# A change to a kernel

A Trainium2 kernel in raw Bass. Each change is traced through the code before it is run; then its result is given, and at the end why.

## The inputs

From the reference program:

~~~python
kernel_name = 'mk_gnn_resnorm_d2_gnn_r8_73b5a0'
~~~

The reference program's inputs, by name, type and shape:

~~~text
x: float32 [12500, 128]
src: int32 [200000]
dst: int32 [200000]
L0_gnn_W_heads: float32 [8, 128, 64]
L0_gnn_a_heads: float32 [8, 128]
L0_gnn_gamma_h: float32 [8, 64]
L0_gnn_beta_h: float32 [8, 64]
L0_gnn_W_out: float32 [512, 128]
L0_gnn_a_out: float32 [256]
L0_gnn_gamma_o: float32 [128]
L0_gnn_beta_o: float32 [128]
L0_gnn_W_res: float32 [128, 128]
L0_gnn_b_res: float32 [128]
L1_gnn_Wl0: float32 [128, 128]
L1_gnn_Wr0: float32 [128, 128]
L1_gnn_b0: float32 [128]
L1_gnn_g0: float32 [128]
L1_gnn_be0: float32 [128]
L1_gnn_rm0: float32 [128]
L1_gnn_rv0: float32 [128]
L1_gnn_Wl1: float32 [128, 128]
L1_gnn_Wr1: float32 [128, 128]
L1_gnn_b1: float32 [128]
L1_gnn_g1: float32 [128]
L1_gnn_be1: float32 [128]
L1_gnn_rm1: float32 [128]
L1_gnn_rv1: float32 [128]
~~~

## The kernel

This version passes the check below. Parts that the changes do not touch are left out, as marked.

~~~python
from contextlib import ExitStack
import numpy as np
import concourse.bass as bass
from concourse import mybir
F32 = mybir.dt.float32
I32 = mybir.dt.int32
I16 = mybir.dt.int16
BF16 = mybir.dt.bfloat16
ALU = mybir.AluOpType
ACT = mybir.ActivationFunctionType
AX = mybir.AxisListType.X
ds = bass.ds
N = 12500
E = 200000
D = 128
H = 8
DH = 64
NP_ = 125
NT = N // NP_
TC = 4
CH = TC * NP_
NC = N // CH
EP = 125
ET = E // EP
TH = 8
# ... lines 26 to 28 left out
WIN = 22
NS = 5
SN = N // NS
NV = NS + 1
WHOLE = NS
SW = SN + WIN
NW = N + WIN
HP = H // 2
# ... lines 37 to 41 left out
SLOPE = 0.2
BN_EPS = 1e-5
LN_EPS = 1e-5
DEN_EPS = 1e-10
TINY = 1.2e-38
BIG = 1e30
class Links:
    def __init__(self, eng, sem, base=0):
        self.eng, self.sem, self.base, self.k = eng, sem, base, 0
    def __call__(self, ins):
        self.k += 1
        ins.then_inc(self.sem, 1)
        self.eng.wait_ge(self.sem, self.base + self.k)
def by_chunk(eng, *stages):
    with eng.Fori(0, NC // 2) as i:
        for stage in stages:
            for u in range(2):
                stage(i * 2, u)
    for stage in stages[:len(stages) * (NC % 2)]:
        stage(NC - 1, 0)
def gnn_kernel(nc, x, src_t, dst_t, dst, W_heads, a_heads, gamma_h, beta_h, W_out, a_out, gamma_o, beta_o,
               W_res, b_res, Wl0, Wr0, b0, g0, be0, rm0, rv0, Wl1, Wr1, b1, g1, be1, rm1, rv1, out):
    ctx = ExitStack()
    with ctx:
        def sb(name, shape, dt=F32):
            return ctx.enter_context(nc.sbuf_tensor(name, shape, dt))
        def psb(name, shape):
            return ctx.enter_context(nc.psum_tensor(name, shape, F32))
        def part(buf, p, at, *dims):
            n = int(np.prod(dims))
            names = "abc"[:len(dims)]
            v = buf[0:p, at:at + n]
            if len(dims) == 1:
                return v
            return v.rearrange(f"p ({' '.join(names)}) -> p {' '.join(names)}", **dict(zip(names, dims)))
        def sem(name):
            return ctx.enter_context(nc.semaphore(name))
        def dram(name, shape, dt=F32):
            return nc.dram_tensor(name, shape, dt).ap()
        t_gat0 = dram("t_gat0", (N, ROW0))
        t_gat1 = dram("t_gat1", (N, ROW1))
        t_sage0 = dram("t_sage0", (N, D))
# ... lines 84 to 97 stand in the diff
        basef = sb("basef", [EP, NV, NPAIR], I16)
        basei = acc[0:EP, 2048:2048 + NV * NPAIR].bitcast(I32)
# ... lines 100 to 115 left out
        smax = sb("smax", [EP, TH, H])
# ... lines 117 to 120 left out
        ident = sb("ident", [128, 128])
        identb = sb("identb", [128, 128], BF16)
# ... lines 123 to 129 stand in the diff
        wa = sb("wa", [128, 2 * H])
        prod = acc[:, 0:HP * D]
        woa = sb("woa", [128, HP, D + 2])
        wob = part(acc, 128, 16768, HP, D + 2)
# ... lines 134 to 142 left out
        brow = sb("brow", [1, D + 2])
        bres = sb("bres", [1, D])
        w_a = sb("w_a", [128, D])
        w_b = sb("w_b", [128, D])
        stg = sb("stg", [128, 2, CH])
        vrow = stg[:, :, :].rearrange("p u n -> p (u n)")[:, 0:5 * D].rearrange("p (i n) -> p i n", i=5)
# ... lines 149 to 157 stand in the diff
        nres = part(acc, NP_, 5120, NT, K0)
        nw3 = acc[0:NP_, 7168:7168 + NT * 3 * K0 // 2].bitcast(BF16).rearrange("p (t k) -> p t k", t=NT)
# ... lines 160 to 172 left out
        xt = part(acc, NP_, 12544, 2, TC, D)
        ht = part(acc, NP_, 12544 + 2 * TC * D, 2, TC, D)
        zt = part(acc, NP_, 12544 + 4 * TC * D, 2, TC, D)
        rowb = part(acc, NP_, 12544 + 4 * TC * D, 2, TC, ROW0)
# ... lines 177 to 189 stand in the diff
        cst = sem("cst")
        cst_l = sem("cst_l")
        alone = sem("alone")
        phase = sem("phase")
        sp_in = sem("sp_in")
# ... lines 195 to 203 left out
        mx_diag = sem("mx_diag")
        mx_bc = sem("mx_bc")
# ... lines 206 to 212 stand in the diff
        idx_in = [sem(f"idx_in{i}") for i in range(2)]
        rows_in = [sem(f"rows_in{i}") for i in range(2)]
# ... lines 215 to 228 left out
        fl_ps = sem("fl_ps")
        fl_sb = sem("fl_sb")
# ... lines 231 to 246 stand in the diff
        ENGINES = 5
        def phase_end(eng, k):
            eng.drain().then_inc(phase, 1)
            eng.wait_ge(phase, ENGINES * k)
        def node_ranges(eng, spec, run, after=None):
# ... lines 252 to 278 left out
        def value(eng, reg, most=MAX_HALVES):
# ... lines 280 to 309 left out
            def store(e, u):
                eng.wait_ge(S["row"], e + (u + 1 + primed))
                eng.dma_start(rows_of(table, e + u), src[:, u, :, 0:width]).then_inc(S[f"out{u}"], 16)
            def stored(e, u):
                eng.wait_ge(S[f"out{u}"], e * 8 + 16)
                eng.sem_inc(S["stored"], 1)
            by_chunk(eng, store, stored)
        @block.gpsimd
        def _(eng):
# ... lines 319 to 322 left out
            eng.memset(ones[:, :], 1.0).then_inc(cst, 1)
            eng.memset(zeros[:, :], 0.0).then_inc(cst, 1)
            link(eng.memset(ident[:, :], 0.0))
            link(eng.memset(sel[:, :, :], 0.0))
            eng.affine_select(out=ident[:, :], in_=ident[:, :], compare_op=ALU.not_equal, fill=1.0, base=0,
# ... lines 328 to 335 stand in the diff
                     allow_small_or_imprecise_dtypes=True).then_inc(cst, 1)
            eng.iota(pidx[:, 1:2], pattern=[[0, 1]], base=SB, channel_multiplier=-1,
                     allow_small_or_imprecise_dtypes=True).then_inc(cst, 1)
            eng.sem_inc(adx_ready, 2)
            eng.sem_inc(sums_ps, 2 * PAIRS)
            eng.sem_inc(sums_used, 2 * PAIRS)
            eng.sem_inc(rhs_ready, PAIRS)
# ... lines 343 to 349 stand in the diff
            pool_store(eng, n_x, 0, rowb, t_gat0, ROW0)
            phase_end(eng, 2)
# ... lines 352 to 371 left out
        def sp_pass(eng, spec, regs, bases):
# ... lines 373 to 377 left out
            def run(s0, v, lo, hi, w0):
# ... lines 379 to 402 left out
                for half in range(2):
# ... lines 404 to 411 stand in the diff
                    eng.dma_start(y1_d[p, :, ds(s * SN + ck * CH, CH)], stg[:, u, :]).then_inc(fl_out[u], 16)
                    for k in ([i - 1] if i else []) + ([i] if i == NCHUNK - 1 else []):
                        eng.wait_ge(fl_out[k % 2], s * (16 * NCHUNK // 2) + 16 * (k // 2 + 1))
                        eng.sem_inc(fl_free, 1)
            node_ranges(eng, spec, run, after)
        def sp_node(eng, S, first, second=None):
            def load(e, u):
                eng.wait_ge(S["stored"], e + (u + 1))
                eng.dma_start(xt[:, u, :, :], rows_of(first, e + u)).then_inc(S[f"in{u}"], 16)
                if second is not None:
                    eng.dma_start(ht[:, u, :, :], rows_of(second, e + u)).then_inc(S[f"in{u}"], 16)
            by_chunk(eng, load)
        def chunk(src, at):
            return src[:, :, ds(at, CH)].rearrange("c p n -> p c n")
        @block.sync
        def _(eng):
# ... lines 428 to 433 left out
            def load(dst_, src_, **kw):
                eng.dma_start(dst_, src_, **kw).then_inc(sp_in, 16)
                n_in[0] += 1
            def store(dst_, src_):
                eng.dma_start(dst_, src_).then_inc(sp_out, 16)
                n_out[0] += 1
# ... lines 440 to 460 left out
            eng.wait_ge(sp_in, 16 * n_in[0])
            phase_end(eng, 1)
# ... lines 463 to 505 stand in the diff
            phase_end(eng, 8)
            sp_pass(eng, S0, regs, bases)
            phase_end(eng, 9)
            def sage_weights(Wl, Wr, vectors):
# ... lines 510 to 513 left out
                eng.wait_ge(sp_in, 16 * n_in[0])
# ... lines 515 to 522 left out
            sp_node(eng, n_fin[2], t_sage0, t_sage1)
# ... lines 524 to 530 stand in the diff
            def front(blk, half, first):
                f = count(eng, nf, MAX_HALVES)
                eng.wait_ge(oht_ps, f)
                eng.activation(oht[:, :, :], p_oht[0:3 * WIN, :, 0:EP], ACT.Copy).then_inc(oht_sb, 1)
            def main(blk, half, next_front):
                m = count(eng, nm, MAX_HALVES)
                eng.wait_ge(exp_arg, m)
                eng.activation(wgt[:, half, :, 0:h], s_d[:, :, 0:h], ACT.Exp).then_inc(wgt_ready, 1)
                next_front()
            def after(s):
                for i in range(NCHUNK):
                    u = i % 2
                    eng.wait_ge(fl_ps, s * NCHUNK + (i + 1))
# ... lines 544 to 558 stand in the diff
                cols = acc[:, ds((e + u) * CH, CH)]
                if affine:
                    ins = eng.activation(aT[:, u, :], cols, ACT.Identity, bias=shf[:, 0:1], scale=scl[:, 0:1])
                else:
                    ins = eng.activation(aT[:, u, :], cols, ACT.Copy)
                ins.then_inc(S["acp"], 1)
                eng.wait_ge(S["xps"], e + (u + 1))
                eng.activation(xT[:, u, :], psc[:, u, 0:CH], ACT.Copy).then_inc(S["xsb"], 1)
# ... lines 567 to 574 left out
        def _(eng):
            nf, nm, nxt = (eng.alloc_register(f"{n}_act") for n in ("nf", "nm", "nxt"))
            eng.reg_mov(nf, 0)
# ... lines 578 to 617 stand in the diff
            phase_end(eng, 11)
# ... lines 619 to 624 left out
        def pe_pass(eng, spec, regs):
# ... lines 626 to 685 left out
            def run(s0, v, lo, hi, w0):
# ... lines 687 to 691 left out
                for q in range(PAIRS):
# ... lines 693 to 704 stand in the diff
                eng.wait_ge(S["xsb"], e + (u + 1))
                for t in range(TC):
# ... lines 707 to 713 stand in the diff
                eng.wait_ge(S["xsb"], e + (u + 3))
# ... lines 715 to 722 stand in the diff
        @block.tensor
        def _(eng):
# ... lines 725 to 728 left out
            eng.wait_ge(cst, 8)
            eng.wait_ge(cand_ready, 1)
            eng.transpose(p_den[0:NCAND, 0:SB], cand[:, :], ident[0:SB, 0:SB]).then_inc(cand_t, 1)
            eng.wait_ge(lh_col, 1)
            eng.matmul(p_adx[0:1, 0:NCAND], ccol[:, 0:1], ident[0:NCAND, 0:NCAND], start=True, stop=True).then_inc(lh_row, 1)
            phase_end(eng, 1)
# ... lines 735 to 759 stand in the diff
                last = eng.matmul(p_den[0:1, 0:D + 2], shf[:, p:p + 1], woa[:, p, :], start=(p == 0), stop=(p == HP - 1))
# ... lines 761 to 768 stand in the diff
                    for p in range(HP):
# ... lines 770 to 807 stand in the diff
                self.eng, self.sem, self.reg, self.k = eng, sem_, reg, 0
                self.base = eng.snap(reg, min_val=0, max_val=16 * MAX_HALVES)
            def __call__(self, ins):
                self.k += 1
                ins.then_inc(self.sem, 1)
                self.eng.wait_ge(self.sem, self.base + self.k)
            def end(self):
                self.eng.reg_add(self.reg, self.reg, self.k)
        def dve_pass(eng, spec, regs, bases):
# ... lines 817 to 821 left out
            def run(s0, v, lo, hi, w0):
# ... lines 823 to 883 left out
                def add_sums(half, before=None):
                    kk = count(eng, nk, MAX_HALVES)
                    link = DynLinks(eng, dve_w, nl)
                    for q in range(PAIRS):
                        if before:
                            before(q)
                        at = eng.snap(bases[q], min_val=0, max_val=spec["cols"])
# ... lines 891 to 897 stand in the diff
                        link(eng.tensor_tensor(a, a, sums(q, h).rearrange("p (h j) -> p h j", h=h), ALU.add))
                        eng.sem_inc(sums_used, 1)
# ... lines 900 to 907 left out
            def after(s):
# ... lines 909 to 911 left out
                eng.sem_inc(rng_done, 1)
                for i in range(NCHUNK):
                    p, ck = i % HP, i // HP
# ... lines 915 to 922 stand in the diff
        def _(eng):
            regs = [eng.alloc_register(f"{n}_dve") for n in ("nb", "nf", "nm", "nk", "nxt", "nl")]
            bases = [eng.alloc_register(f"base_dve{q}") for q in range(PAIRS)]
            for r in regs:
# ... lines 927 to 946 stand in the diff
                    link(eng.tensor_copy(nw3[:, :, r * k:(r + 1) * k], rest))
                    if r < 2:
                        link(tt(nres[:, :, 0:k], rest, nw3[:, :, r * k:(r + 1) * k], ALU.subtract))
                        rest = nres[:, :, 0:k]
                eng.sem_inc(win_ready, 1)
# ... lines 952 to 1009 left out
            def score_rows(e, u):
                eng.wait_ge(S[f"in{u}"], e * 8 + 16)
                eng.tensor_copy(rowb[:, u, :, 0:D], xt[:, u, :, :])
                eng.wait_ge(S["mps"], e + (u + 3))
                sc = psa[0:NP_, u, 0:TC * 2 * H].rearrange("p (t k) -> p t k", t=TC)
                eng.tensor_copy(rowb[:, u, :, D:D + H], sc[:, :, 0:H]).then_inc(S["row"], 1)
# ... lines 1016 to 1052 stand in the diff
            def inverse_sqrt(out_, var, eps, k):
                link(ts(out_, var, eps, None, ALU.add))
                eng.sem_inc(sqrt_arg, 1)
# ... lines 1056 to 1067 left out
            eng.sem_inc(bn_ready, 1)
            eng.wait_ge(bias_ps, 1)
# ... lines 1070 to 1084 stand in the diff
            link(eng.memset(smax[:, :, :], -BIG))
            link(eng.memset(s1col[:, :], float(N)))
# ... lines 1087 to 1094 stand in the diff
                cols = acc[:, ds((e + u) * CH, CH)]
# ... lines 1096 to 1114 stand in the diff
                    own(last)
                    eng.sem_inc(alone, 1)
                    for t in range(TC):
                        last = eng.bn_aggr(lnmv[:, u, t, :], lnst[:, u, t, :])
                    own(last)
                    own(ts(lnr[:, u, :], lnmv[:, u, :, 1], LN_EPS, None, ALU.add))
                    eng.sem_inc(S["var"], 1)
                def scale(e, u):
                    own = Links(eng, S["own_b"], (e + u) * 2)
                    eng.wait_ge(S["std"], e + (u + 1))
                    own(eng.reciprocal(lnr[:, u, :], lnr[:, u, :]))
                    for t in range(TC):
                        z = zt[:, u, t, :]
                        last = ts(z, z, lnmv[:, u, t, 0:1], lnr[:, u, t:t + 1], ALU.subtract, ALU.mult)
# ... lines 1129 to 1156 stand in the diff
                inverse_sqrt(rv_, rv_, BN_EPS, k)
                link(tt(g_, g_, rv_, ALU.mult))
                link(tt(w_a[:, :], w_a[:, :], g_, ALU.mult))
                link(tt(w_b[:, :], w_b[:, :], g_, ALU.mult))
# ... lines 1161 to 1187 stand in the diff
    from concourse.bass_utils import run_bass_kernel_spmd
    def by_tile(a):
# ... lines 1190 to 1211 left out
~~~

## The check

Each version is built for the chip and then run in the instruction-level simulator with its race detector on. The run must end, and the outputs must be finite and agree with the reference within bounds. A version can fail by a data race, a semaphore race, a deadlock, NaN or inf, wrong values, a read of memory that it has not written, or a refusal by the build. The simulator fills memory that was never written with NaN and refuses most reads of bytes that still belong to an earlier tile.

## Change 1, to the kernel above

~~~diff
--- before.py
+++ after.py
@@ -84,14 +84,14 @@
         t_sage1 = dram("t_sage1", (N, D))
         win0_d = dram("win0_d", (3, NW, K0), BF16)
         win1_d = dram("win1_d", (3, NW, K1), BF16)
-        dsc0_d = dram("dsc0_d", (H, N))
-        dsc1_d = dram("dsc1_d", (1, N))
-        den0_d = dram("den0_d", (H, N))
+        bnd0_d = dram("bnd0_d", (NP_, NT * H))
+        bnd1_d = dram("bnd1_d", (NP_, NT))
         y1_d = dram("y1_d", (HP, D, N))
         base_d = dram("base_d", (NV, NPAIR), I32)
         baser_d = dram("baser_d", (NV, NPAIR), I32)
         acc = sb("acc", [128, H * SW])
-        den = sb("den", [H, NW])
+        den = sb("den", [3 * H, NW])
+        recT = den[:, :].bitcast(BF16)
         acc8 = acc[:, :].rearrange("p (h n) -> p h n", h=H)
         dstf = sb("dstf", [EP, ET], I16)
         dsti = acc[0:EP, 0:ET].bitcast(I32)
@@ -123,7 +123,10 @@
         iota_w = sb("iota_w", [EP, WIN])
         ones = sb("ones", [128, CH])
         zeros = sb("zeros", [128, 128])
-        sel = sb("sel", [H, HP, 128])
+        sel = part(acc, 3 * H, 17800, HP, 128)
+        selb = sb("selb", [3 * H, HP, 128], BF16)
+        onesb = sb("onesb", [3, 128], BF16)
+        rcnt = sb("rcnt", [NP_, NT])
         w_sb = acc[:, 14400:14400 + H * DH].rearrange("p (h j) -> p h j", h=H)
         wz = sb("wz", [128, H, 128])
         a_bc = acc[:, 16384:16384 + 2 * H * DH].rearrange("p (h j) -> p h j", h=H)
@@ -149,9 +152,7 @@
         col1 = sb("col1", [128, 2 * H])
         amax = sb("amax", [128, H])
         a8 = sb("a8", [H, 1])
-        m8 = sb("m8", [H, 1])
         t8 = sb("t8", [H, H])
-        big8 = sb("big8", [H, 128])
         nsc = part(acc, NP_, 0, NT, 2 * H)
         nwin = part(acc, NP_, 2048, NT, K0)
         nlr = part(acc, NP_, 4096, NT, H)
@@ -177,13 +178,17 @@
         xT = part(acc, 128, 16768, 2, CH)
         aT = part(acc, 128, 16768 + 2 * CH, 2, CH)
         y1 = part(acc, 128, 8192, 2, HP, CH)
-        d8, q8, e8, r8 = (part(acc, H, 12544 + 2 * CH * i, 2, CH) for i in range(4))
+        dslot = part(acc, H, 12544, 2, CH)
+        bnode, dnode, rest = (part(acc, NP_, at, NT * H) for at in (13600, 18488, 15700))
+        rparts = acc[0:NP_, 17288:17288 + NT * 3 * H // 2].bitcast(BF16).rearrange("p (t k) -> p t k", t=NT)
+        rslot = acc[0:NP_, 16600:16600 + TC * 3 * H].bitcast(BF16).rearrange("p (u t k) -> p u t k", u=2, t=TC)
         lnst = sb("lnst", [NP_, 2, TC, 6])
         lnmv = sb("lnmv", [NP_, 2, TC, 2])
         lnr = sb("lnr", [NP_, 2, TC])
         psa = psb("psa", [128, 4, 512])
         psc = psb("psc", [128, 4, 512])
         p_oht = psc[:, 0, :].bitcast(BF16).rearrange("p (t n) -> p t n", t=TH)
+        p_turn = [psc[:, u, :].bitcast(BF16).rearrange("p (t n) -> p t n", t=2 * TC) for u in range(2)]
         p_adx = psc[:, 1, :]
         p_den = psc[:, 2, :]
         p_dens = (psc[:, 2, :], psc[:, 3, :])
@@ -206,7 +211,6 @@
         win_ready = sem("win_ready")
         sqrt_arg = sem("sqrt_arg")
         sqrt_done = sem("sqrt_done")
-        m_ready = sem("m_ready")
         bn_ready = sem("bn_ready")
         bias_ps = sem("bias_ps")
         bias_sb = sem("bias_sb")
@@ -231,16 +235,15 @@
         fl_out = [sem(f"fl_out{i}") for i in range(2)]
         fl_free = sem("fl_free")
         rng_done = sem("rng_done")
-        den_out = sem("den_out")
         def phase_sems(name, plain, primed=()):
             S = {k: sem(f"{name}_{k}") for k in tuple(plain) + tuple(primed)}
             S["primed"] = [S[k] for k in primed]
             return S
-        n_x = phase_sems("n_x", ("in0", "in1", "xps", "row", "out0", "out1"), ("xsb", "mps", "msb", "asb", "stored"))
-        n_bn = phase_sems("n_bn", ("in0", "in1", "add", "bound", "expd", "rec", "bc", "row", "stat", "own", "out0", "out1"))
-        n_msg = phase_sems("n_msg", ("in0", "in1", "out0", "out1"), ("mps", "row", "msb", "dsb", "used", "stored"))
-        n_gn = phase_sems("n_gn", ("in0", "in1", "add", "bound", "expd", "rec", "bc", "own"), ("row",))
-        n_c = [phase_sems(f"n_c{k}", ("rec", "bc", "own")) for k in range(2)]
+        n_x = phase_sems("n_x", ("in0", "in1", "xps", "row", "out0", "out1"), ("xsb", "mps", "msb", "stored"))
+        n_bn = phase_sems("n_bn", ("in0", "in1", "bc"), ("row", "stat"))
+        n_msg = phase_sems("n_msg", ("in0", "in1", "bc", "out0", "out1"), ("nrm", "mps", "row", "msb", "stored"))
+        n_gn = phase_sems("n_gn", ("bc",), ("row",))
+        n_den = [phase_sems(f"n_d{k}", ("cp", "dif", "ex", "parts", "rs"), ("ps", "dn", "tps", "rt")) for k in range(3)]
         n_fin = [phase_sems(f"n_f{k}", ("in0", "in1", "xps", "acp", "var", "std", "row", "own_a", "own_b", "out0", "out1"),
                             ("xsb", "mps", "msb", "stored")) for k in range(3)]
         block = ctx.enter_context(nc.Block())
@@ -328,8 +331,12 @@
                               pattern=[[-1, 128]], channel_multiplier=1).then_inc(cst, 1)
             for r in range(2):
                 v = sel[:, :, r * DH:(r + 1) * DH]
-                eng.affine_select(out=v, in_=v, compare_op=ALU.not_equal, fill=1.0, base=-r,
-                                  pattern=[[-2, HP], [0, DH]], channel_multiplier=1).then_inc(cst, 1)
+                for k in range(3):
+                    ins = eng.affine_select(out=v, in_=v, compare_op=ALU.not_equal, fill=1.0, base=-H * k - r,
+                                            pattern=[[-2, HP], [0, DH]], channel_multiplier=1)
+                    if k < 2:
+                        link(ins)
+                ins.then_inc(cst, 1)
             eng.iota(iota_w[:, :], pattern=[[1, WIN]], base=0, channel_multiplier=0,
                      allow_small_or_imprecise_dtypes=True).then_inc(cst, 1)
             eng.iota(pidx[:, 0:1], pattern=[[0, 1]], base=1, channel_multiplier=1,
@@ -343,7 +350,7 @@
             eng.sem_inc(den_ps, 1)
             eng.sem_inc(fl_sb, 2)
             eng.sem_inc(fl_free, 2)
-            for S in (n_x, n_bn, n_msg, n_gn, *n_fin):
+            for S in (n_x, n_bn, n_msg, n_gn, *n_den, *n_fin):
                 for s_ in S["primed"]:
                     eng.sem_inc(s_, 2)
             phase_end(eng, 1)
@@ -404,8 +411,6 @@
                     eng.wait_ge(idx_in[half], value(eng, ni) * 16)
                 eng.sem_inc(alone, 1)
             def after(s):
-                eng.wait_ge(rng_done, s + 1)
-                eng.dma_start(den0_d[:, ds(s * SN, SN)], den[:, 0:SN]).then_inc(den_out, 16)
                 for i in range(NCHUNK):
                     p, ck, u = i % HP, i // HP, i % 2
                     eng.wait_ge(fl_sb, s * NCHUNK + (i + 1 + 2))
@@ -463,43 +468,31 @@
             sp_node(eng, n_x, x)
             eng.wait_ge(win_ready, 1)
             store_windows(win0_d, K0)
-            eng.wait_ge(n_x["asb"], NC + 2)
-            store(dsc0_d, den[:, 0:N])
+            store(bnd0_d, bnode)
             eng.wait_ge(sp_out, 16 * n_out[0])
             phase_end(eng, 2)
             sp_pass(eng, G0, regs, bases)
-            eng.wait_ge(den_out, 16 * NS)
             phase_end(eng, 3)
-            S = n_bn
+            load(bnode[:, :], bnd0_d)
             def load_chunk(e, u):
-                eng.dma_start(y1[:, u, :, :], chunk(y1_d, (e + u) * CH)).then_inc(S[f"in{u}"], 16)
-                eng.dma_start(d8[:, u, :], den0_d[:, ds((e + u) * CH, CH)]).then_inc(S[f"in{u}"], 16)
-                eng.dma_start(q8[:, u, :], dsc0_d[:, ds((e + u) * CH, CH)]).then_inc(S[f"in{u}"], 16)
-            def store_chunk(e, u):
-                eng.wait_ge(S["row"], e + (u + 1))
-                eng.dma_start(chunk(y1_d, (e + u) * CH), y1[:, u, :, :]).then_inc(S[f"out{u}"], 16)
-            def chunk_free(e, u):
-                eng.wait_ge(S["stat"], e + (u + 1))
-                eng.wait_ge(S[f"out{u}"], e * 8 + 16)
-                eng.sem_inc(alone, 1)
-            by_chunk(eng, load_chunk, store_chunk, chunk_free)
+                eng.wait_ge(n_bn["stat"], e + (u + 1))
+                eng.dma_start(y1[:, u, :, :], chunk(y1_d, (e + u) * CH)).then_inc(n_bn[f"in{u}"], 16)
+            by_chunk(eng, load_chunk)
+            eng.wait_ge(sp_in, 16 * n_in[0])
             phase_end(eng, 4)
             def load_again(e, u):
-                eng.wait_ge(n_msg["used"], e + (u + 1))
+                eng.wait_ge(n_msg["mps"], e + (u + 1))
                 eng.dma_start(y1[:, u, :, :], chunk(y1_d, (e + u) * CH)).then_inc(n_msg[f"in{u}"], 16)
             by_chunk(eng, load_again)
             eng.wait_ge(win_ready, 2)
             store_windows(win1_d, K1)
-            store(dsc1_d, den[0:1, 0:N])
+            store(bnd1_d, bnode[:, 0:NT])
             eng.wait_ge(sp_out, 16 * n_out[0])
             phase_end(eng, 5)
             sp_pass(eng, G1, regs, bases)
             phase_end(eng, 6)
+            load(bnode[:, 0:NT], bnd1_d)
             load(w_a[:, :], W_res)
-            def load_scores(e, u):
-                eng.wait_ge(n_gn["row"], e + (u + 1))
-                eng.dma_start(q8[0:1, u, :], dsc1_d[:, ds((e + u) * CH, CH)]).then_inc(n_gn[f"in{u}"], 16)
-            by_chunk(eng, load_scores)
             eng.wait_ge(sp_in, 16 * n_in[0])
             phase_end(eng, 7)
             sp_node(eng, n_fin[0], x)
@@ -524,7 +517,9 @@
             phase_end(eng, 14)
         LOADS_1 = 16 * 11
         LOADS_T = 16 * 13
-        LOADS_10 = LOADS_T + 16 + 16 * 7
+        LOADS_4 = LOADS_T + 16
+        LOADS_7 = LOADS_4 + 16
+        LOADS_10 = LOADS_7 + 16 + 16 * 7
         LOADS_13 = LOADS_10 + 16 * 7
         def act_pass(eng, spec, nf, nm, nxt):
             h = spec["heads"]
@@ -544,15 +539,24 @@
                     eng.wait_ge(fl_free, s * NCHUNK + (i + 1))
                     eng.activation(stg[:, u, :], psa[:, u, 0:CH], ACT.Copy).then_inc(fl_sb, 1)
             node_ranges(eng, spec, lambda s0, v, lo, hi, w0: halves(eng, lo, hi, nxt, front, main), after)
-        def act_bound(eng, S, h, loads):
-            eng.wait_ge(m_ready, 1 if h == H else 2)
-            def add(e, u):
-                eng.wait_ge(S[f"in{u}"], e * (8 * loads) + 16 * loads)
-                eng.activation(e8[0:h, u, :], q8[0:h, u, :], ACT.Identity, bias=a8[0:h, 0:1]).then_inc(S["add"], 1)
-            def exponential(e, u):
-                eng.wait_ge(S["bound"], e + (u + 1))
-                eng.activation(e8[0:h, u, :], r8[0:h, u, :], ACT.Exp, bias=m8[0:h, 0:1], scale=-1.0).then_inc(S["expd"], 1)
-            by_chunk(eng, add, exponential)
+        def act_den(eng, S, h):
+            def copy(e, u):
+                eng.wait_ge(S["ps"], e + (u + 1))
+                eng.activation(dslot[0:h, u, :], den[0:h, ds((e + u) * CH, CH)], ACT.Copy).then_inc(S["cp"], 1)
+            by_chunk(eng, copy)
+        def act_reciprocals(eng, S, h):
+            eng.wait_ge(S["dif"], 1)
+            eng.activation(rest[:, 0:NT * h], rest[:, 0:NT * h], ACT.Exp, scale=-1.0).then_inc(S["ex"], 1)
+            eng.wait_ge(S["parts"], 1)
+            def chunk_parts(e, u):
+                eng.wait_ge(S["tps"], e + (u + 1))
+                eng.activation(rslot[:, u, :, 0:3 * h], rparts[:, ds((e + u) * TC, TC), 0:3 * h],
+                               ACT.Copy).then_inc(S["rs"], 1)
+            def turned(e, u):
+                eng.wait_ge(S["tps"], e + (u + 3))
+                eng.activation(recT[0:3 * h, ds((e + u) * CH, CH)].rearrange("p (t n) -> p t n", t=TC),
+                               p_turn[u][0:3 * h, 0:TC, 0:NP_], ACT.Copy).then_inc(S["rt"], 1)
+            by_chunk(eng, chunk_parts, turned)
         def act_node(eng, S, affine, norm):
             def copies(e, u):
                 eng.wait_ge(S["mps"], e + (u + 1))
@@ -578,40 +582,43 @@
             eng.reg_mov(nm, 0)
             eng.wait_ge(cst, 8)
             eng.activation(identb[:, :], ident[:, :], ACT.Copy)
+            eng.activation(selb[:, :, :], sel[:, :, :], ACT.Copy)
+            eng.activation(onesb[:, :], ones[0:3, 0:128], ACT.Copy)
             phase_end(eng, 1)
             S = n_x
             def copy_x(e, u):
                 eng.wait_ge(S["mps"], e + (u + 1))
                 eng.wait_ge(S["xps"], e + (u + 1))
                 eng.activation(xT[:, u, :], psc[:, u, 0:CH], ACT.Copy).then_inc(S["xsb"], 1)
-            def copy_scores(e, u):
-                eng.wait_ge(S["mps"], e + (u + 3))
-                eng.activation(den[:, ds((e + u) * CH, CH)], psc[0:H, 2 + u, 0:CH], ACT.Copy).then_inc(S["asb"], 1)
-            by_chunk(eng, copy_x, copy_scores)
+            by_chunk(eng, copy_x)
             phase_end(eng, 2)
             act_pass(eng, G0, nf, nm, nxt)
             phase_end(eng, 3)
-            act_bound(eng, n_bn, H, 3)
+            act_den(eng, n_den[0], H)
+            act_reciprocals(eng, n_den[0], H)
             act_sqrt(eng, scl[:, :], 1)
             phase_end(eng, 4)
             S = n_msg
             def copy_rows(e, u):
                 eng.wait_ge(S["mps"], e + (u + 3))
                 eng.wait_ge(S["stored"], e + (u + 1))
-                eng.wait_ge(S["msb"], e + (u + 1))
-                eng.activation(rowb[:, u, :, 0:D + 2].rearrange("p (a b) k -> p a b k", a=2),
-                               psa[0:NP_, 2 * u:2 * u + 2, 0:2 * (D + 2)].rearrange("p a (b k) -> p a b k", b=2),
-                               ACT.Copy).then_inc(S["row"], 1)
+                products = psa[0:NP_, 2 * u:2 * u + 2, 0:2 * (D + 2)].rearrange("p a (b k) -> p a b k", b=2)
+                eng.activation(nsc[:, ds((e + u) * TC, TC), 0:2].rearrange("p (a b) k -> p a b k", a=2),
+                               products[:, :, :, D:D + 2], ACT.Copy).then_inc(S["msb"], 1)
+                eng.activation(rowb[:, u, :, 0:D + 1].rearrange("p (a b) k -> p a b k", a=2),
+                               products[:, :, :, 0:D + 1], ACT.Copy).then_inc(S["row"], 1)
             by_chunk(eng, copy_rows)
             phase_end(eng, 5)
             act_pass(eng, G1, nf, nm, nxt)
             phase_end(eng, 6)
-            act_bound(eng, n_gn, 1, 1)
+            act_den(eng, n_den[1], 1)
+            act_reciprocals(eng, n_den[1], 1)
             act_sqrt(eng, scl[:, 0:1], 2)
             phase_end(eng, 7)
             act_node(eng, n_fin[0], True, True)
             phase_end(eng, 8)
             phase_end(eng, 9)
+            act_den(eng, n_den[2], 1)
             act_sqrt(eng, vrow[:, 4, :], 3)
             phase_end(eng, 10)
             act_node(eng, n_fin[1], False, False)
@@ -693,12 +700,31 @@
                     eng.matmul(sums(q, h), zeros[:, :], ones[:, 0:h * WIN], start=True, stop=True).then_inc(sums_ps, 1)
                 halves(eng, lo, hi, nxt, front, main)
             node_ranges(eng, spec, run, after)
-        def pe_max(eng, h, k, spread):
+        def pe_max(eng, h, k):
             eng.wait_ge(mx_part, k)
             eng.transpose(p_den[0:h, 0:EP], col1[0:EP, 0:h], ident[0:EP, 0:EP]).then_inc(mx_t, 1)
-            if spread:
-                eng.wait_ge(mx_diag, spread)
-                eng.matmul(p_adx[:, 0:h], ones[0:h, 0:128], t8[0:h, 0:h], start=True, stop=True).then_inc(mx_bc, 1)
+            eng.wait_ge(mx_diag, k)
+            eng.matmul(p_adx[:, 0:h], ones[0:h, 0:128], t8[0:h, 0:h], start=True, stop=True).then_inc(mx_bc, 1)
+        def pe_den(eng, S, h):
+            def turn(e, u):
+                eng.wait_ge(S["dn"], e + (u + 1))
+                eng.wait_ge(S["cp"], e + (u + 1))
+                eng.sem_inc(alone, 1)
+                for t in range(TC):
+                    last = eng.transpose(psa[0:NP_, u, t * h:(t + 1) * h], dslot[0:h, u, t * NP_:(t + 1) * NP_],
+                                         ident[0:h, 0:h])
+                last.then_inc(S["ps"], 1)
+            by_chunk(eng, turn)
+        def pe_reciprocals(eng, S, h):
+            def turn(e, u):
+                eng.wait_ge(S["rt"], e + (u + 1))
+                eng.wait_ge(S["rs"], e + (u + 1))
+                for t in range(TC):
+                    last = eng.transpose(p_turn[u][0:3 * h, t, 0:NP_], rslot[:, u, t, 0:3 * h], identb[0:NP_, 0:NP_])
+                last.then_inc(S["tps"], 1)
+            by_chunk(eng, turn)
+            eng.wait_ge(S["rt"], NC + 2)
+            eng.sem_inc(alone, 1)
         def pe_transpose(eng, S, tile, loads):
             def stage(e, u):
                 eng.wait_ge(S[f"in{u}"], e * (8 * loads) + 16 * loads)
@@ -707,7 +733,7 @@
                     last = eng.transpose(psc[:, u, t * NP_:(t + 1) * NP_], tile[:, u, t, :], ident[0:NP_, 0:NP_])
                 last.then_inc(S["xps"], 1)
             return stage
-        def pe_node(eng, S, tile, loads, left_w, right_w, bias):
+        def pe_node(eng, S, tile, loads, left_w, right_w, bias, split):
             def products(e, u):
                 eng.wait_ge(S["msb"], e + (u + 1))
                 eng.wait_ge(S["acp"], e + (u + 1))
@@ -715,8 +741,9 @@
                 for t in range(TC):
                     o = psa[0:NP_, u, t * D:(t + 1) * D]
                     cols = slice(t * NP_, (t + 1) * NP_)
-                    eng.matmul(o, aT[:, u, cols], left_w, start=True, stop=False)
-                    eng.matmul(o, xT[:, u, cols], right_w, start=False, stop=False)
+                    left_o = psa[0:NP_, 2 + u, t * D:(t + 1) * D] if split else o
+                    eng.matmul(left_o, aT[:, u, cols], left_w, start=True, stop=split)
+                    eng.matmul(o, xT[:, u, cols], right_w, start=split, stop=False)
                     last = eng.matmul(o, ones[0:1, 0:NP_], bias, start=False, stop=True)
                 last.then_inc(S["mps"], 1)
             by_chunk(eng, pe_transpose(eng, S, tile, loads), products)
@@ -735,25 +762,28 @@
             S = n_x
             def node_scores(e, u):
                 eng.wait_ge(S["msb"], e + (u + 1))
-                eng.wait_ge(S["asb"], e + (u + 1))
                 eng.wait_ge(S["xsb"], e + (u + 3))
                 for t in range(TC):
-                    eng.matmul(psa[0:NP_, u, t * 2 * H:(t + 1) * 2 * H], xT[:, u, t * NP_:(t + 1) * NP_], wa[:, :],
-                               start=True, stop=True)
-                eng.matmul(psc[0:H, 2 + u, 0:CH], wa[:, H:2 * H], xT[:, u, :], start=True, stop=True).then_inc(S["mps"], 1)
+                    last = eng.matmul(psa[0:NP_, u, t * 2 * H:(t + 1) * 2 * H], xT[:, u, t * NP_:(t + 1) * NP_],
+                                      wa[:, :], start=True, stop=True)
+                last.then_inc(S["mps"], 1)
             by_chunk(eng, pe_transpose(eng, S, xt, 1), node_scores)
-            eng.wait_ge(S["asb"], NC + 2)
-            pe_max(eng, H, 1, 1)
+            eng.wait_ge(S["xsb"], NC + 2)
+            pe_max(eng, H, 1)
             phase_end(eng, 2)
             pe_pass(eng, G0, regs)
             phase_end(eng, 3)
-            pe_max(eng, H, 2, 0)
-            S = n_bn
+            pe_max(eng, H, 2)
+            pe_den(eng, n_den[0], H)
+            pe_reciprocals(eng, n_den[0], H)
+            def spread_chunk(banks, e, u):
+                for p in range(HP):
+                    last = eng.matmul(banks[:, p, 0:CH], selb[:, p, :], recT[:, ds((e + u) * CH, CH)],
+                                      start=True, stop=True)
+                return last
             def spread_heads(e, u):
-                eng.wait_ge(S["rec"], e + (u + 1))
-                for p in range(HP):
-                    last = eng.matmul((psa, psc)[u][:, p, 0:CH], sel[:, p, :], r8[:, u, :], start=True, stop=True)
-                last.then_inc(S["bc"], 1)
+                eng.wait_ge(n_bn["row"], e + (u + 1))
+                spread_chunk((psa, psc)[u], e, u).then_inc(n_bn["bc"], 1)
             by_chunk(eng, spread_heads)
             eng.wait_ge(bn_ready, 1)
             for p in range(HP):
@@ -761,8 +791,11 @@
             last.then_inc(bias_ps, 1)
             phase_end(eng, 4)
             S = n_msg
+            def spread_again(e, u):
+                eng.wait_ge(S["nrm"], e + (u + 2))
+                spread_chunk(psc, e, u).then_inc(S["bc"], 1)
             def messages(e, u):
-                eng.wait_ge(S[f"in{u}"], e * 8 + 16)
+                eng.wait_ge(S["nrm"], e + (u + 3))
                 eng.wait_ge(S["row"], e + (u + 1))
                 for t in range(TC):
                     o = psa[0:NP_, 2 * u + t // 2, (t % 2) * (D + 2):(t % 2 + 1) * (D + 2)]
@@ -770,38 +803,32 @@
                         eng.matmul(o, y1[:, u, p, t * NP_:(t + 1) * NP_], wob[:, p, :], start=(p == 0), stop=False)
                     last = eng.matmul(o, ones[0:1, 0:NP_], brow[:, :], start=False, stop=True)
                 last.then_inc(S["mps"], 1)
-                eng.wait_ge(S["dsb"], e + (u + 1))
-                o = psc[0:1, u, 0:CH]
-                for p in range(HP):
-                    eng.matmul(o, wob[:, p, D + 1:D + 2], y1[:, u, p, :], start=(p == 0), stop=False)
-                eng.matmul(o, brow[:, D + 1:D + 2], ones[0:1, 0:CH], start=False, stop=True).then_inc(S["used"], 1)
-            by_chunk(eng, messages)
-            eng.wait_ge(S["dsb"], NC + 2)
-            pe_max(eng, 1, 3, 2)
+            by_chunk(eng, spread_again, messages)
+            pe_max(eng, 1, 3)
             phase_end(eng, 5)
             pe_pass(eng, G1, regs)
             phase_end(eng, 6)
-            pe_max(eng, 1, 4, 0)
-            def spread_row(S):
-                def spread(e, u):
-                    eng.wait_ge(S["rec"], e + (u + 1))
-                    eng.matmul(psa[:, u, 0:CH], ones[0:1, 0:128], r8[0:1, u, :], start=True, stop=True).then_inc(S["bc"], 1)
-                by_chunk(eng, spread)
-            spread_row(n_gn)
+            pe_max(eng, 1, 4)
+            pe_den(eng, n_den[1], 1)
+            pe_reciprocals(eng, n_den[1], 1)
+            def spread_row(e, u):
+                eng.wait_ge(n_gn["row"], e + (u + 1))
+                eng.matmul(psa[:, u, 0:CH], onesb[:, :], recT[0:3, ds((e + u) * CH, CH)],
+                           start=True, stop=True).then_inc(n_gn["bc"], 1)
+            by_chunk(eng, spread_row)
             phase_end(eng, 7)
-            pe_node(eng, n_fin[0], xt, 1, ident[:, :], w_a[:, :], bres[:, :])
+            pe_node(eng, n_fin[0], xt, 1, ident[:, :], w_a[:, :], bres[:, :], False)
             phase_end(eng, 8)
             pe_pass(eng, S0, regs)
             phase_end(eng, 9)
-            spread_row(n_c[0])
+            pe_den(eng, n_den[2], 1)
             phase_end(eng, 10)
-            pe_node(eng, n_fin[1], xt, 1, w_a[:, :], w_b[:, :], brow[:, 0:D])
+            pe_node(eng, n_fin[1], xt, 1, w_a[:, :], w_b[:, :], brow[:, 0:D], True)
             phase_end(eng, 11)
             pe_pass(eng, S1, regs)
             phase_end(eng, 12)
-            spread_row(n_c[1])
             phase_end(eng, 13)
-            pe_node(eng, n_fin[2], ht, 2, w_a[:, :], w_b[:, :], brow[:, 0:D])
+            pe_node(eng, n_fin[2], ht, 2, w_a[:, :], w_b[:, :], brow[:, 0:D], True)
             phase_end(eng, 14)
         class DynLinks:
             def __init__(self, eng, sem_, reg):
@@ -891,7 +918,7 @@
                         a = acc_v[:, :, ds(at, WIN)]
                         eng.wait_ge(sums_ps, kk * PAIRS + (q + 1 + PAIRS))
                         if spec["count"]:
-                            dn = den[0:h, ds(at, WIN)]
+                            dn = den[0:h, ds(at + s0, WIN)]
                             eng.tensor_tensor(dn, dn, p_dens[half][0:h, q * WIN:(q + 1) * WIN],
                                               ALU.add).then_inc(dve_w, 1)
                             link.k += 1
@@ -915,8 +942,7 @@
                     eng.wait_ge(fl_ps, s * NCHUNK + (i + 1))
                     end = SW if ck == NFC - 1 else (ck + 1) * CH
                     link(eng.memset(acc8[:, 2 * p:2 * p + 2, ck * CH:end], 0.0))
-                eng.wait_ge(den_out, s * 16 + 16)
-                link(eng.memset(den[:, 0:SW], 0.0))
+                link(eng.tensor_scalar(den[0:H, ds(s * SN + SN, WIN)], ones[0:H, 0:WIN], 0.0, None, ALU.mult))
                 eng.sem_inc(alone, 1)
             node_ranges(eng, spec, run, after)
         @block.vector
@@ -927,20 +953,19 @@
                 eng.reg_mov(r, 0)
             link = Links(eng, dve_l)
             ts, tt = eng.tensor_scalar, eng.tensor_tensor
-            def dve_max(h, src, k, spread):
+            def dve_max(h, src, k):
                 eng.tensor_reduce(col1[0:EP, 0:h], src.rearrange("p m h -> p h m"), axis=AX, op=ALU.max).then_inc(mx_part, 1)
                 eng.wait_ge(mx_t, k)
-                top = a8 if spread else m8
-                link(eng.tensor_reduce(top[0:h, :], p_den[0:h, 0:EP], axis=AX, op=ALU.max))
-                if spread:
-                    ts(t8[0:h, 0:h], ident[0:h, 0:h], a8[0:h, 0:1], None, ALU.mult).then_inc(mx_diag, 1)
-                    eng.wait_ge(mx_bc, spread)
-                    link(eng.tensor_copy(amax[:, 0:h], p_adx[:, 0:h]))
+                link(eng.tensor_reduce(a8[0:h, :], p_den[0:h, 0:EP], axis=AX, op=ALU.max))
+                ts(t8[0:h, 0:h], ident[0:h, 0:h], a8[0:h, 0:1], None, ALU.mult).then_inc(mx_diag, 1)
+                eng.wait_ge(mx_bc, k)
+                link(eng.tensor_copy(amax[:, 0:h], p_adx[:, 0:h]))
             def window_rows(h):
                 sc, k = nsc[:, :, h:2 * h], 2 * h + 1
                 link(tt(nlr[:, :, 0:h], sc, amax[0:NP_, 0:h].unsqueeze(1).to_broadcast([NP_, NT, h]), ALU.add))
                 link(eng.scalar_tensor_tensor(nwin[:, :, h:2 * h], nlr[:, :, 0:h], SLOPE, nlr[:, :, 0:h], ALU.mult, ALU.max))
                 link(eng.tensor_copy(nwin[:, :, 0:h], sc))
+                link(eng.tensor_copy(bnode[:, 0:NT * h].rearrange("p (t h) -> p t h", h=h), nwin[:, :, h:2 * h]))
                 link(eng.memset(nwin[:, :, 2 * h:2 * h + 1], 1.0))
                 rest = nwin[:, :, 0:k]
                 for r in range(3):
@@ -1016,37 +1041,54 @@
                 eng.tensor_copy(nsc[:, ds((e + u) * TC, TC), :], sc).then_inc(S["msb"], 1)
             by_chunk(eng, score_rows)
             eng.wait_ge(S["msb"], NC + 2)
-            dve_max(H, nsc[:, :, 0:H], 1, 1)
+            dve_max(H, nsc[:, :, 0:H], 1)
             window_rows(H)
             phase_end(eng, 2)
             clear_sums(True)
             dve_pass(eng, G0, regs, bases)
             phase_end(eng, 3)
-            dve_max(H, smax[:, :, :], 2, 0)
-            eng.sem_inc(m_ready, 1)
-            def reciprocals(S, h, dens):
-                def bound(e, u):
-                    eng.wait_ge(S["add"], e + (u + 1))
-                    a = e8[0:h, u, :]
-                    eng.scalar_tensor_tensor(r8[0:h, u, :], a, SLOPE, a, ALU.mult, ALU.max).then_inc(S["bound"], 1)
-                def inverse(e, u):
-                    own = Links(eng, S["own"], (e + u) * 3)
-                    eng.wait_ge(S["expd"], e + (u + 1))
-                    own(eng.scalar_tensor_tensor(d8[0:h, u, :], e8[0:h, u, :], DEN_EPS, dens(e, u), ALU.mult, ALU.add))
-                    own(ts(d8[0:h, u, :], d8[0:h, u, :], TINY, None, ALU.max))
-                    own(eng.reciprocal(r8[0:h, u, :], d8[0:h, u, :]))
-                    eng.sem_inc(S["rec"], 1)
-                return bound, inverse
+            dve_max(H, smax[:, :, :], 2)
+            def denominators(S, h):
+                def keep(e, u):
+                    eng.wait_ge(S["ps"], e + (u + 3))
+                    ts(dnode[:, ds((e + u) * (TC * h), TC * h)], psa[0:NP_, u, 0:TC * h], 1.0, None,
+                       ALU.mult).then_inc(S["dn"], 1)
+                by_chunk(eng, keep)
+                eng.wait_ge(S["dn"], NC + 2)
+                eng.sem_inc(alone, 1)
+            def reciprocals(S, h, loads):
+                def by_node(buf):
+                    return buf[:, 0:NT * h].rearrange("p (t h) -> p t h", h=h)
+                eng.wait_ge(sp_in, loads)
+                link(tt(by_node(rest), by_node(bnode), amax[0:NP_, 0:h].unsqueeze(1).to_broadcast([NP_, NT, h]),
+                        ALU.subtract))
+                eng.sem_inc(S["dif"], 1)
+                eng.wait_ge(S["ex"], 1)
+                dn = dnode[:, 0:NT * h]
+                link(eng.scalar_tensor_tensor(dn, rest[:, 0:NT * h], DEN_EPS, dn, ALU.mult, ALU.add))
+                link(ts(dn, dn, TINY, None, ALU.max))
+                link(eng.reciprocal(dn, dn))
+                left = by_node(dnode)
+                for r in range(3):
+                    part_r = rparts[:, :, r * h:(r + 1) * h]
+                    link(eng.tensor_copy(part_r, left))
+                    if r < 2:
+                        link(tt(by_node(rest), left, part_r, ALU.subtract))
+                        left = by_node(rest)
+                eng.sem_inc(S["parts"], 1)
+            denominators(n_den[0], H)
+            reciprocals(n_den[0], H, LOADS_4)
             def normalise_heads(e, u):
                 S = n_bn
+                eng.wait_ge(S[f"in{u}"], e * 8 + 16)
                 eng.wait_ge(S["bc"], e + (u + 1))
                 yv = y1[:, u, :, :]
                 tt(yv, yv, (psa, psc)[u][:, :, 0:CH], ALU.mult).then_inc(S["row"], 1)
-                eng.wait_ge(S["row"], e + (u + 1))
+                eng.wait_ge(S["row"], e + (u + 3))
                 for p in range(HP):
                     last = eng.bn_stats(stats[:, p, ds(e + u, 1), :].rearrange("p o k -> p (o k)"), y1[:, u, p, :])
                 last.then_inc(S["stat"], 1)
-            by_chunk(eng, *reciprocals(n_bn, H, lambda e, u: d8[:, u, :]), normalise_heads)
+            by_chunk(eng, normalise_heads)
             eng.drain().then_inc(dve_l, 1)
             link.k += 1
             eng.wait_ge(dve_l, link.k)
@@ -1070,15 +1112,14 @@
             link(eng.tensor_copy(brow[:, :], p_den[0:1, 0:D + 2]))
             phase_end(eng, 4)
             S = n_msg
-            def keep_scores(e, u):
-                eng.wait_ge(S["row"], e + (u + 3))
-                ts(nsc[:, ds((e + u) * TC, TC), 0:2], rowb[:, u, :, D:D + 2], 1.0, None, ALU.mult).then_inc(S["msb"], 1)
-                eng.wait_ge(S["used"], e + (u + 3))
-                ts(den[0:1, ds((e + u) * CH, CH)], psc[0:1, u, 0:CH], 1.0, None, ALU.mult).then_inc(S["dsb"], 1)
-            by_chunk(eng, keep_scores)
+            def normalise_again(e, u):
+                eng.wait_ge(S[f"in{u}"], e * 8 + 16)
+                eng.wait_ge(S["bc"], e + (u + 1))
+                yv = y1[:, u, :, :]
+                tt(yv, yv, psc[:, :, 0:CH], ALU.mult).then_inc(S["nrm"], 1)
+            by_chunk(eng, normalise_again)
             eng.wait_ge(S["msb"], NC + 2)
-            dve_max(1, nsc[:, :, 0:1], 3, 2)
-            eng.wait_ge(S["dsb"], NC + 2)
+            dve_max(1, nsc[:, :, 0:1], 3)
             window_rows(1)
             phase_end(eng, 5)
             clear_sums(True)
@@ -1087,8 +1128,9 @@
             link(eng.memset(roff[:, :], 0.0))
             dve_pass(eng, G1, regs, bases)
             phase_end(eng, 6)
-            dve_max(1, smax[:, :, 0:1], 4, 0)
-            eng.sem_inc(m_ready, 1)
+            dve_max(1, smax[:, :, 0:1], 4)
+            denominators(n_den[1], 1)
+            reciprocals(n_den[1], 1, LOADS_7)
             def normalise(e, u):
                 S = n_gn
                 eng.wait_ge(S["bc"], e + (u + 1))
@@ -1096,19 +1138,27 @@
                 tt(cols, cols, psa[:, u, 0:CH], ALU.mult).then_inc(S["row"], 1)
                 eng.wait_ge(S["row"], e + (u + 3))
                 eng.bn_stats(stats[:, 0, ds(e + u, 1), :].rearrange("p o k -> p (o k)"), cols)
-            by_chunk(eng, *reciprocals(n_gn, 1, lambda e, u: den[0:1, ds((e + u) * CH, CH)]), normalise)
+            by_chunk(eng, normalise)
             eng.drain().then_inc(dve_l, 1)
             link.k += 1
             eng.wait_ge(dve_l, link.k)
             batch_norm(1, go[:, :], bo[:, :], 2)
             phase_end(eng, 7)
-            def layer_norm(S):
+            def product(bank):
+                return psa[0:NP_, bank, 0:TC * D].rearrange("p (t n) -> p t n", t=TC)
+            def means_and_rest(own, e, u):
+                z = zt[:, u, :, :]
+                own(tt(z, product(2 + u), rcnt[:, ds((e + u) * TC, TC)].unsqueeze(2).to_broadcast([NP_, TC, D]), ALU.mult))
+                own(tt(z, z, product(u), ALU.add))
+            def layer_norm(S, split):
                 def centre(e, u):
-                    own = Links(eng, S["own_a"], (e + u) * 4)
+                    own = Links(eng, S["own_a"], (e + u) * (6 if split else 4))
                     eng.wait_ge(S["mps"], e + (u + 3))
                     eng.wait_ge(S["stored"], e + (u + 1))
                     z = zt[:, u, :, :]
-                    own(tt(z, psa[0:NP_, u, 0:TC * D].rearrange("p (t n) -> p t n", t=TC), xt[:, u, :, :], ALU.add))
+                    if split:
+                        means_and_rest(own, e, u)
+                    own(tt(z, z if split else product(u), xt[:, u, :, :], ALU.add))
                     eng.sem_inc(S["msb"], 1)
                     for t in range(TC):
                         last = eng.bn_stats(lnst[:, u, t, :], zt[:, u, t, :])
@@ -1129,28 +1179,12 @@
                     own(last)
                     eng.sem_inc(S["row"], 1)
                 by_chunk(eng, centre, scale)
-            layer_norm(n_fin[0])
+            layer_norm(n_fin[0], False)
             phase_end(eng, 8)
             clear_sums(True)
             link(eng.memset(roff[:, :], 0.0))
             dve_pass(eng, S0, regs, bases)
             phase_end(eng, 9)
-            def neighbour_means(S, first):
-                def inverse(e, u):
-                    own = Links(eng, S["own"], (e + u) * (3 if first else 1))
-                    cnt = den[0:1, ds((e + u) * CH, CH)]
-                    if first:
-                        own(ts(d8[0:1, u, :], cnt, 1.0, None, ALU.max))
-                        own(eng.reciprocal(r8[0:1, u, :], d8[0:1, u, :]))
-                        own(ts(cnt, r8[0:1, u, :], 1.0, None, ALU.mult))
-                    else:
-                        own(ts(r8[0:1, u, :], cnt, 1.0, None, ALU.mult))
-                    eng.sem_inc(S["rec"], 1)
-                def scale(e, u):
-                    eng.wait_ge(S["bc"], e + (u + 1))
-                    cols = acc[:, ds((e + u) * CH, CH)]
-                    tt(cols, cols, psa[:, u, 0:CH], ALU.mult)
-                by_chunk(eng, inverse, scale)
             def fold(loads, k):
                 eng.wait_ge(sp_in, loads)
                 b_, g_, be_, rm_, rv_ = (vrow[:, i, :] for i in range(5))
@@ -1161,27 +1195,28 @@
                 link(tt(b_, b_, rm_, ALU.subtract))
                 link(tt(b_, b_, g_, ALU.mult))
                 link(tt(brow[:, 0:D], b_[0:1, :], be_[0:1, :], ALU.add))
-            neighbour_means(n_c[0], True)
+            denominators(n_den[2], 1)
+            link(ts(rcnt[:, :], dnode[:, 0:NT], 1.0, None, ALU.max))
+            link(eng.reciprocal(rcnt[:, :], rcnt[:, :]))
             fold(LOADS_10, 3)
             phase_end(eng, 10)
             S = n_fin[1]
             def relu(e, u):
                 eng.wait_ge(S["mps"], e + (u + 3))
                 eng.wait_ge(S["stored"], e + (u + 1))
-                ts(zt[:, u, :, :], psa[0:NP_, u, 0:TC * D].rearrange("p (t n) -> p t n", t=TC), 0.0, None,
-                   ALU.max).then_inc(S["row"], 1)
-                eng.wait_ge(S["row"], e + (u + 1))
+                own = Links(eng, S["own_a"], (e + u) * 2)
+                means_and_rest(own, e, u)
                 eng.sem_inc(S["msb"], 1)
+                ts(zt[:, u, :, :], zt[:, u, :, :], 0.0, None, ALU.max).then_inc(S["row"], 1)
             by_chunk(eng, relu)
             phase_end(eng, 11)
             clear_sums(False)
             link(eng.memset(roff[:, :], 0.0))
             dve_pass(eng, S1, regs, bases)
             phase_end(eng, 12)
-            neighbour_means(n_c[1], False)
             fold(LOADS_13, 4)
             phase_end(eng, 13)
-            layer_norm(n_fin[2])
+            layer_norm(n_fin[2], True)
             phase_end(eng, 14)
 def kernel(x, src, dst, **weights):
     import concourse.bacc as bacc
~~~

### Trace

1. The hunks in order.
- Declarations: `bnd0_d` and `bnd1_d` replace `dsc*`/`den0_d`. `den` grows to 24 rows, with bf16 view `recT`. `sel` moves to acc 17800. `selb`, `onesb` and `rcnt` are new; `m8` and `big8` go. Views `dslot`, `bnode`, `dnode`, `rest`, `rparts`, `rslot`, and `p_turn` on psc 0/1.
- Semaphores: `m_ready`, `den_out` and `n_c` removed. `n_den` gets nine names in three copies; `n_x`, `n_bn`, `n_msg` and `n_gn` change.
- Pool: `sel` built with three selects per r; `n_den` primed by 2.
- SP: denominator stores removed, `bnode` stored and loaded, y1 loads regated.
- Load constants: `LOADS_4` and `LOADS_7` added.
- ACT: `act_den`, `act_reciprocals`, copies of `selb`/`onesb`, a new `copy_rows`.
- PE: `pe_max`, `pe_den`, `pe_reciprocals`, `spread_chunk`, split products.
- DVE: global `den` index, window clear, `denominators`, `reciprocals`, `normalise_again`, `means_and_rest`.

2. Does acc have room? N=12500, NT=100, CH=500, NC=25, SW=2522, so acc has 20176 columns. `dslot` 12544..13544, `bnode` 13600..14400, `rest` 15700..16500, `rslot` 16600..16696, `wob` 16768..17288, `rparts` 17288..18488, `dnode` 18488..19288. y1 is 8192..12192. These are disjoint. In phases 7 and 10 the sums end at 12522, below `dslot`. In phase 2 `bnode` lies over `ht`, which that phase does not load, and above `xt`, which ends at 13568.

3. `sel`: condition p - 8k - 2j - r. Each earlier select is linked before the next, and the last increments `cst` once per r, so the total stays 8. ACT copies `sel` into `selb` after `eng.wait_ge(cst, 8)` and before `phase_end(eng, 1)`. `xT`/`aT`, which overlap `sel`, come later.

4. Global `den` index. Range s may spill into columns s*2500+2500..+22. The new `tensor_scalar` zeroes exactly those, linked, before range s+1. At s=4 it reaches 12522 = NW. The body of `clear_sums` and the definition of `s0` are left out, so nothing is concluded from them.

5. `n_den` ring. `turn` 0 and 1 need dn>=1,2 (primed 2) and cp>=1,2. `copy` needs ps>=1,2 (primed). `keep` 0 needs ps>=3. Middle chunk 12: the turn needs dn>=13, so 11 kept (0..10), which frees bank 0. Last chunk 24: dn>=25, so chunk 22 is kept; the final dn is 27 = NC+2. The ring neither stalls nor reuses a bank early.

6. Can `recT` overwrite `den` while it is read? `turned` follows `parts`, which follows dn>=27, which follows every `cp`. All reads of den rows 0..7 are complete. Can `p_turn[1]` hit `p_adx` while DVE copies `amax`? PE waits on `rs`, and ACT produces that only after `parts`, later than the `amax` copy in DVE order with its link. The bank is free.

7. Transposes to bf16: output [24,125] at t*128. The Trainium skill, "PSUM — Partial Sum Buffer", says an odd count zeroes the following half-word. That is slot 125 of 128, never read. Operands: `rslot` [125,24] and `identb` [125,125], both bf16. Legal.

8. Phase 4 spreads. `pe_reciprocals` ends with rt>=27, so `recT` is complete and psc 0/1 are free. `spread_heads` chunk 0 needs row>=1, chunk 2 needs row>=3, so chunk 0 is multiplied. SP loads chunk 2 only at stat>=3. DVE waits row>=e+u+3 before `bn_stats`. All are met.

9. Phase 5. PE order is spread 0, spread 1, messages 0, messages 1. Spread 1 needs nrm>=3, so DVE has finished chunk 0 in psc. Messages 0 needs nrm>=3. Load of chunk 2 needs mps>=3, so messages 0 is done. ACT waits mps>=e+u+3; PE reuses the psa pair on row>=e+u+1, posted by the second ACT read in ACT's FIFO. `pe_max(eng, 1, 3)` follows nrm>=27. No cycle. ROW1 is in the omitted lines, so whether column D+1 is stored cannot be told.

10. Arithmetic: the old form was exp(m8 - bound). The new `rest` = bound - amax with scale=-1.0 gives the same. Node order matches: column t*125+p goes to partition p, tile t. The three bf16 parts use 24 rows, with `selb` ones at h+8k.

11. Loads. Phase 4: one SP load on `sp_in` (`bnode`), the y1 loads use `n_bn` semaphores, and DVE waits for LOADS_4 = 208+16 = 224. SP waits for the same total before `phase_end(eng, 4)`. With one DMA outstanding on `sp_in`, 224 means it has landed.

12. Phase 7: SP issues `load(bnode[:, 0:NT], bnd1_d)` and directly `load(w_a[:, :], W_res)`; both add 16 to `sp_in`, starting at 224. SP's own wait is for the total, 256. DVE, however, runs `reciprocals(n_den[1], 1, LOADS_7)` with `eng.wait_ge(sp_in, loads)`, loads = 240. Can 240 be reached without `bnode`? The increments come from up to 16 engines per DMA. The page "DMA: Bandwidth & Descriptors" says completion is not FIFO per issuing engine, and that two DMAs in flight on one semaphore can fill each other's count. `bnode` spreads over 125 partitions, whose largest divisor up to 16 is 5; `w_a` over 128, k=16. So 11 increments of `bnode` come at once from the sequencer, and any five of the sixteen from `w_a` meet 240 while `bnode` is still moving.

13. Does another wait close it? DVE passes `dve_max` and `denominators`, which wait on mx_t, mx_bc, ps, dn and DVE's own links; none comes from SP. SP's wait for 256 precedes only `phase_end(eng, 7)`, after DVE's read. So the `tt` reading `bnode` has no proper order after its DMA. In time the long denominator loop probably leaves both DMAs landed, so the values would be right; the wait itself stays ambiguous.

14. Other waits on `sp_in`: LOADS_10 = 240+16+112 = 368, the full count at that point with the seven weight loads; LOADS_13 = 480, again full. Only LOADS_7 is partial with another load outstanding, as far as the printed lines show.

15. Remaining places. `layer_norm` with split has 2+1+1+1+1 = 6 links, base (e+u)*6. `relu` has 2, base (e+u)*2. `left_o` sits in bank 2+u, closed with stop=True; o starts in bank u. Both are read before `msb`. `rcnt` is a separate buffer, linked, and survives to phase 14. `mx_diag` and `mx_bc` count 1..4 in both engines.

16. Weighing: the rings, banks and values hold. The one open point is the phase 7 wait for 240, which increments of either of two unordered DMAs can meet. It is present on every schedule as a structural fault, and would be reported as a semaphore race, with a data race on `bnode` as the neighbouring reading. The forecast is a failure by semaphore race.

Verdict before the run: it fails with a semaphore race (chance of passing: 23 in 100).

### Result

The version failed with a semaphore race.

~~~text
SemaphoreRace: DVE (I-6198) waits for semaphore $104 sp_in >= 240, which can be met by SP (I-1782) (incremented it to 240) and also by SP (I-1783) (incremented it to 256): on hardware the wait may pass after either.
~~~

## Trying a fix

Step 12 found this fault. DVE's I-6198 is the `LOADS_7` wait for 240; I-1782 and I-1783 are SP's `bnode` and `w_a` loads. A repair must count both, so the wait should ask for 256 while `LOADS_10` stays 368.

~~~diff
--- before.py
+++ after.py
@@ -519,6 +519,6 @@
         LOADS_T = 16 * 13
         LOADS_4 = LOADS_T + 16
-        LOADS_7 = LOADS_4 + 16
-        LOADS_10 = LOADS_7 + 16 + 16 * 7
+        LOADS_7 = LOADS_4 + 16 * 2
+        LOADS_10 = LOADS_7 + 16 * 7
         LOADS_13 = LOADS_10 + 16 * 7
         def act_pass(eng, spec, nf, nm, nxt):
~~~

At 256 every increment of both loads is needed, so `bnode` has landed before `tt` reads it. The next loads on `sp_in` follow `phase_end(eng, 7)`, which DVE reaches after its wait, so none can stand in. `LOADS_10` and `LOADS_13` stay 368 and 480, and no new cycle arises because SP issues both loads without waiting on DVE. The remaining risk is a second fault in the new rings or in lines left out. Chance of passing: 77 in 100.

The patched version passed the check.

The run confirms the cause and the patch: the wait for 256 passes the check; the patched version was not run on a chip. The patch cures the fault and gives up only the freedom of DVE to read `bnode` before `w_a` has landed. "A repair must count both" is too strong: an SP wait for 240 between the two loads would also order them. No other printed wait on `sp_in` needs mending.

## Why change 1 failed

The deciding rule is in the message and in the Trainium skill ("DMA: Bandwidth & Descriptors"): with two DMAs in flight on one semaphore, a partial count does not prove that the first has landed. Before the change the phase 7 scores came in on `n_gn`'s own semaphores, `w_a` was the one load then on `sp_in`, and SP waited for the full total before `phase_end(eng, 7)`.

A chip could be harmed: DVE could read bytes of `bnode` that the load has not yet written. This was not run on a chip, and the denominator work before the wait orders nothing against the two loads.

The trace in hindsight. The forecast was right. Step 12 decided it, and step 13 then checked that DVE's other waits do not come from SP.

One detail of step 3 is false: only `aT` (acc columns 17768..18768) overlaps `sel` (17800..18312), since `xT` ends at 17768. It does not touch the forecast. The result confirms the doubt of step 13 that the wait has no proper order. Its remark that both loads have "probably" landed is a guess about timing. The neighbouring data race on `bnode` in step 16 is removed by the wait for the full total. Step 4 left the body of `clear_sums` and `s0` open, and step 9 left ROW1 open. The patched version differs from the failing one only in the load constants, so those points raise no failure in the check.

To carry over. When a change adds a DMA load to a semaphore that counts several loads, list every load that can be in flight at each wait, and check that the awaited value is their full total, or that the increments of every load it leaves out are ordered after the wait or after the increments that it counts.
